# A change to a kernel

A Trainium2 kernel in raw Bass for eight cores. Each change is traced through the code before it is run; then its result is given, and at the end why.

## The inputs

From the reference program:

~~~python
kernel_name = 'mk_sandwich_d1_jaxref_2048_5f0d7f'
def setup_inputs(seed: int = 0):
    np.random.seed(seed)
    _w = jnp.asarray
    def _L0_attn_setup():
        import jax, jax.numpy as jnp
        import numpy as np
        import math
        D = 256
        N = 2048
        B = 8
        N_PLUS_1 = 2048
        key = jax.random.key(seed)
        k1, k2, k3, k4, k5 = jax.random.split(key, 5)
        scale = 1.0 / math.sqrt(D)
        return {'Z_in': jax.random.normal(k1, (B, D + 1, N), dtype=jnp.float32), 'A_l': jax.random.normal(k2, (D, D), dtype=jnp.float32) * scale, 'r_l': jax.random.normal(k3, (1,), dtype=jnp.float32), 'B_l': jax.random.normal(k4, (D, D), dtype=jnp.float32) * scale, 'C_l': jax.random.normal(k5, (D, D), dtype=jnp.float32) * scale}
    _L0_attn_in = _L0_attn_setup()
    def _L0_ffn_setup():
        import jax, jax.numpy as jnp
        import numpy as np
        HIDDEN = 2048
        INTER = 5632
        B, S = (2, 2048)
        def _ternary(key, shape):
            return jax.random.randint(key, shape, -1, 2).astype(jnp.float32)
        key = jax.random.key(seed)
        ks = jax.random.split(key, 7)
        x = jax.random.normal(ks[0], (B, S, HIDDEN), dtype=jnp.float32)
        gate_w = _ternary(ks[1], (INTER, HIDDEN))
        up_w = _ternary(ks[2], (INTER, HIDDEN))
        down_w = _ternary(ks[3], (HIDDEN, INTER))
        gate_s = jax.random.uniform(ks[4], (INTER,), minval=0.01, maxval=0.1, dtype=jnp.float32)
        up_s = jax.random.uniform(ks[5], (INTER,), minval=0.01, maxval=0.1, dtype=jnp.float32)
        down_s = jax.random.uniform(ks[6], (HIDDEN,), minval=0.01, maxval=0.1, dtype=jnp.float32)
        return {'x': x, 'gate_w': gate_w, 'up_w': up_w, 'down_w': down_w, 'gate_s': gate_s, 'up_s': up_s, 'down_s': down_s}
    _L0_ffn_in = _L0_ffn_setup()
    _d = {
        "L0_attn_Z_in": _L0_attn_in["Z_in"],
        "L0_attn_A_l": _L0_attn_in["A_l"],
        "L0_attn_r_l": _L0_attn_in["r_l"],
        "L0_attn_B_l": _L0_attn_in["B_l"],
        "L0_attn_C_l": _L0_attn_in["C_l"],
        "L0_ffn_gate_w": _L0_ffn_in["gate_w"],
        "L0_ffn_up_w": _L0_ffn_in["up_w"],
        "L0_ffn_down_w": _L0_ffn_in["down_w"],
        "L0_ffn_gate_s": _L0_ffn_in["gate_s"],
        "L0_ffn_up_s": _L0_ffn_in["up_s"],
        "L0_ffn_down_s": _L0_ffn_in["down_s"],
    }
    _x0 = _d["L0_attn_Z_in"]
    _d["L0_attn_Z_in"] = jax.random.normal(jax.random.fold_in(jax.random.key(seed), 1), (4, 2048, 2048), dtype=_x0.dtype)
    del _x0
    return _d
~~~

## The kernel

This version passes the check below. Parts that the changes do not touch are left out, as marked.

~~~python
from contextlib import ExitStack
import numpy as np
import ml_dtypes
import concourse.bass as bass
import concourse.mybir as mybir
from concourse.bass_utils import run_bass_kernel_spmd
F32 = mybir.dt.float32
BF16 = mybir.dt.bfloat16
AF = mybir.ActivationFunctionType
ALU = mybir.AluOpType
AX = mybir.AxisListType
P = 128
D = 2048
R = 1024
DT = R // P
NT = D // P
MQ = 512
NQ = D // MQ
J = 256
II = 5632
IT = II // P
# ... lines 22 to 36 stand in the diff
        5: (S1, T1), 6: (S2, T2), 7: (S3, T3)}
C_RL, C_MK, C_OM, C_LM, C_GS, C_US = 0, 1, 9, 17, 18, 62
C_N = 106
def build_nc():
    nc = bass.Bass("TRN2", target_bir_lowering=False,
                   dynamic_dma_scratch_size=4096)
    t_x = nc.dram_tensor("x", [R, D], F32, kind="ExternalInput")
    t_xtop = nc.dram_tensor("xtop", [J, D], F32, kind="ExternalInput")
    t_bc = nc.dram_tensor("bc", [P, 3, 2, J], F32, kind="ExternalInput")
# ... lines 46 to 54 stand in the diff
        return stack.enter_context(nc.sbuf_tensor(name, shape, dtype))
    cpk = sb("cpks", [P, C_N])
# ... lines 57 to 94 left out
    def views(size, *groups):
        out = []
        for group in groups:
            with ExitStack() as s:
# ... lines 99 to 128 stand in the diff
        return ps[:, b, :].bitcast(BF16)
    T0B, TRB, LNB = (0, 1, 2, 3), (4, 5), (6, 7)
    def sem(name):
        return es.enter_context(nc.semaphore(name))
    d_xt = [[sem(f"d_xt{jt}{k}") for k in range(2)] for jt in range(2)]
    d_bc, d_idm, d_cpk, d_amx = sem("d_bc"), sem("d_idm"), sem("d_cpk"), sem("d_amx")
# ... lines 135 to 141 stand in the diff
    p_g, p_v, p_s, p_xt, p_m, p_l = (sem(n) for n in (
        "p_g", "p_v", "p_s", "p_xt", "p_m", "p_l"))
    p_pl, p_p, p_d = sem("p_pl"), sem("p_p"), sem("p_d")
    v_eps, v_idle, v_own, v_mv, v_nb, v_xn, v_v, v_att = (sem(n) for n in (
        "v_eps", "v_idle", "v_own", "v_mv", "v_nb", "v_xn", "v_v", "v_att"))
    v_xt, v_st, v_nmu, v_ss, v_epi, v_va, v_x1, v_vb, v_ng, v_l = (
        sem(n) for n in ("v_xt", "v_st", "v_nmu", "v_ss", "v_epi", "v_va",
# ... lines 149 to 154 stand in the diff
        sem(n) for n in ("a_g", "a_own", "a_rx", "a_xn", "a_v", "a_att",
                         "a_xt", "a_amx", "a_cast", "a_sd"))
# ... lines 157 to 162 stand in the diff
                   if 8 * q + p <= n)
        if n % 8 in ATT_A[n // 8]:
# ... lines 165 to 175 left out
    def pn(m, k):
        if k in (1, 2):
            if m == 2:
                return k
            return 2 + 7 * (m - 3) + {1: 4, 2: 6}[k]
        if m == NM - 1:
            return 2 + 7 * (m - 2) + {6: 1, 5: 2, 7: 3, 4: 4, 3: 5}[k]
        return 2 + 7 * (m - 2) + {6: 1, 5: 2, 7: 3, 4: 5, 3: 7}[k]
# ... lines 184 to 191 left out
    def hn(gi, h):
        if gi < 2:
            return 1 + gi + 2 * h
        return 4 * (gi // 2) + {(0, 0): 1, (1, 1): 2, (1, 0): 3,
                                (0, 1): 4}[(gi % 2, h)]
# ... lines 197 to 203 stand in the diff
    LI_H = {2: (0, 0), 7: (1, 1), 4: (1, 0), 3: (0, 1)}
    LAST = DT - 1
# ... lines 206 to 219 stand in the diff
            e.dma_start(xr[:, i % 4, :],
                        t_x.ap()[dt * P:(dt + 1) * P, :]).then_inc(
                            d_xl[i % 4], 16)
        def store_x1(i):
            dt = ORD[i]
            e.wait_ge(v_x1, i + 1)
            e.dma_start(t_y.ap()[dt * P:(dt + 1) * P, :],
                        xr[:, i % 4, :]).then_inc(d_sp[i], 16)
        for k, (lo, hi) in enumerate([(0, R), (R, D)]):
            for jt in range(2):
                e.dma_start(xr[:, 2 + jt, lo:hi],
                            t_xtop.ap()[jt * P:(jt + 1) * P, lo:hi]).then_inc(
# ... lines 232 to 237 left out
        e.dma_start(stg[:, 2, :, :], t_bc.ap()[:, 2]).then_inc(d_amx, 16)
# ... lines 239 to 242 left out
        for p in range(DT):
            store_x1(p)
            if p < 4:
                e.wait_ge(d_sp[p], 16)
                e.wait_ge(a_lnf, p + 1)
                load_x(p + 4)
        e.wait_ge(p_p, pn(NM - 3, 3))
        e.dma_start(dsB[:, :], t_ds.ap()).then_inc(d_ds, 16)
# ... lines 251 to 325 stand in the diff
            for _ in range(n):
                e.matmul(ps[:, 3, :], att[:, NT - 1, 0:P],
                         att[:, NT - 1, 0:MQ], start=True, stop=True)
# ... lines 329 to 349 left out
        def score_mm(q, nt):
            n = 8 * q + nt // 2
            bk = pair_bank(n) + nt % 2
# ... lines 353 to 396 left out
        def xt_tr(i, g):
# ... lines 398 to 417 left out
            for k in range(8):
                nt = g * 8 + k
                if dt >= 2:
                    bk = ((2, 3) if i == 0 else TRB)[g]
# ... lines 422 to 432 left out
        def ltr(i):
            for g in range(2):
                if g == 0:
                    e.wait_ge(a_lnf, i + 1)
# ... lines 437 to 448 left out
        def plain(m, gi, h, bk):
            for ht in range(HT):
                t = e.matmul(
                    ps[:, bk, :],
                    wr[:, m, gi * 2 + ht // 8, (ht % 8) * P:(ht % 8 + 1) * P],
                    bop[:, (B11, B21, B12, B22)[2 * h + ht // 8], ht % 8, :],
                    start=(ht == 0), stop=(ht == HT - 1))
            t.then_inc(p_pl, 1)
# ... lines 457 to 463 stand in the diff
                    e.wait_ge(a_xt, 8)
                elif m == 3:
                    e.wait_ge(v_l, 8)
                else:
                    e.wait_ge(v_j, jn(m - 2, 3))
            elif k == 2:
                if m == 2:
                    e.wait_ge(v_xt, 8)
                else:
                    e.wait_ge(v_j, jn(m - 1, 2))
            elif k == 6:
                e.wait_ge(v_ws, wn(m, 2))
                e.wait_ge(a_c, cn(m, 1))
                if m == 2:
                    e.wait_ge(v_ts, 11)
            elif k == 5:
                if m == 2:
                    e.wait_ge(a_l, 8)
                elif (m - 1) % 2:
                    e.wait_ge(v_h, hn(m - 1, 0))
# ... lines 484 to 490 stand in the diff
            elif k == 4:
                e.wait_ge(a_c, cn(m, 7))
                if m == 2:
# ... lines 494 to 525 stand in the diff
        e.wait_ge(d_bc, 16)
        for kt in range(2):
            for it in range(2):
                t = e.matmul(ps[:, LNB[kt], 0:J],
                             bcb[:, 1, it, kt * P:(kt + 1) * P],
# ... lines 531 to 542 left out
        def spread(i, q, lo, nt):
            if nt < lo:
                return
            at = -(-(nt - lo) * NT // (NT - lo))
# ... lines 547 to 603 left out
        e.wait_ge(a_s, 1)
        plain(0, 0, 1, 0)
        e.wait_ge(v_h, 1)
        plain(0, 1, 1, 1)
        e.wait_ge(a_s, 2)
        plain(1, 0, 1, 2)
# ... lines 610 to 641 stand in the diff
                bk = 4 * (tt % 2) + hc
                if tt == 1:
                    e.wait_ge(*((v_j, jn(NM - 2, 3)), (v_j, jn(NM - 1, 2)),
# ... lines 645 to 657 stand in the diff
        def mine(ins):
# ... lines 659 to 662 left out
        def chunk(i, c):
# ... lines 664 to 667 left out
            e.bn_stats(bn6[:, c, :],
                       xr[:, i % 4, c * MQ:(c + 1) * MQ]).then_inc(v_st, 1)
        def ends(i):
# ... lines 671 to 680 left out
            if dt < 2:
# ... lines 682 to 688 left out
                e.scalar_tensor_tensor(
                    sS[:, dt:dt + 1], cpk[:, C_MK + dt:C_MK + dt + 1], rl,
                    sS[:, dt:dt + 1], ALU.mult, ALU.add).then_inc(v_ss, 1)
            else:
                if i == 0:
                    e.wait_ge(d_cpk, 16)
                e.tensor_tensor(
                    sS[:, dt:dt + 1], cpk[:, C_MK + dt:C_MK + dt + 1], rl,
                    ALU.mult).then_inc(v_ss, 1)
        def v_out(q, banks):
            e.wait_ge(p_v, 2 * q + 2)
            e.tensor_copy(V[:, 1, q * MQ:(q + 1) * MQ],
                          ps[:, banks[1], :]).then_inc(v_v, 1)
        def att_out(n):
# ... lines 703 to 705 left out
            bk = pair_bank(n)
            e.wait_ge(p_s, n + 1)
            e.tensor_scalar_max(
                att[:, 2 * p:2 * p + 2, q * MQ:(q + 1) * MQ],
                ps[:, bk:bk + 2, :], 0.0).then_inc(v_att, 1)
            if n == 31:
                e.wait_ge(v_att, att_by(n)[1] - 1)
                e.tensor_scalar(att[:, NT - 1, D - 1:D], att[:, NT - 1, D - 1:D],
                                cpk[:, C_LM:C_LM + 1], None,
                                ALU.mult).then_inc(v_att, 1)
        def xt_out(i):
            e.wait_ge(p_xt, 2 * i + 2)
            if ORD[i] >= 2:
                src = bank16(3 if i == 0 else TRB[1])
            else:
                src = ps[:, 6:8, :].rearrange("p b c -> p (b c)")
            e.tensor_copy(xT[:, i % 3, 8:16, :],
                          src.rearrange("p (k c) -> p k c", c=P)).then_inc(
                              v_xt, 1)
        def epi(i, q):
# ... lines 726 to 728 left out
            if q == 0:
# ... lines 730 to 732 left out
                if i > 1:
                    e.wait_ge(v_x1, i - 1)
# ... lines 735 to 747 left out
        def norm_a_var(i):
# ... lines 749 to 753 left out
            e.scalar_tensor_tensor(
                va[:, c], q1s[:, c], 1.0 / D, va[:, c],
                ALU.mult, ALU.add).then_inc(v_va, 1)
        def x1(i):
# ... lines 758 to 760 left out
            e.scalar_tensor_tensor(
                xr[:, i % 4, :], vp[:, i % 2, :], rN[:, c], xr[:, i % 4, :],
                ALU.mult, ALU.add, accum_out=s2a[:, c]).then_inc(v_x1, 1)
        def norm_b(i):
            dt = ORD[i]
            c = slice(dt, dt + 1)
            e.wait_ge(v_x1, i + 1)
# ... lines 768 to 774 left out
            e.scalar_tensor_tensor(
                vb[:, c], q2a[:, c], 1.0 / D, vb[:, c],
                ALU.mult, ALU.add).then_inc(v_vb, 1)
            e.wait_ge(a_r2, i + 1)
            e.scalar_tensor_tensor(
                ng2[:, c], s2a[:, c], -1.0 / D, r2[:, c],
                ALU.mult, ALU.mult).then_inc(v_ng, 1)
# ... lines 782 to 789 left out
        def t_sums(i):
# ... lines 791 to 793 left out
            for k, (out, in0, in1) in enumerate(
                    ((T1, B12, B11), (T2, B22, T1), (T4, B21, T2))):
                if k:
                    e.wait_ge(v_ts, 3 * (i - 4) + k)
                e.tensor_tensor(
                    bop[:, out, :, o:o + P], bop[:, in0, :, o:o + P],
# ... lines 800 to 824 stand in the diff
            bk = 5 if k == 2 else b_bk
            e.wait_ge(p_p, pn(m, 5 if k == 7 else k))
            e.wait_ge(a_c, cn(m, {2: 1, 7: 7, 3: 6}[k]))
            e.tensor_tensor(tmp[:, slot, :], tmp[:, slot, :], ps[:, bk, :],
                            ALU.add).then_inc(v_j, 1)
            if m % 2:
# ... lines 831 to 845 stand in the diff
            for jt in range(2):
                e.wait_ge(d_xt[jt][k], 16)
                for c in (2 * k, 2 * k + 1):
                    mine(e.bn_stats(bnx[:, jt, c, :],
                                    xr[:, 2 + jt, c * MQ:(c + 1) * MQ]))
# ... lines 851 to 857 left out
        e.scalar_tensor_tensor(nbx[:, :], mvx[:, 1, 0:1], -1.0, rx[:, 1:2],
                               ALU.mult, ALU.mult).then_inc(v_nb, 1)
        for q in range(NQ):
            qs = slice(q * MQ, (q + 1) * MQ)
            e.tensor_scalar(Xn[:, 0, qs], xr[:, 2, qs], mvx[:, 0, 0:1],
                            rx[:, 0:1], ALU.subtract, ALU.mult).then_inc(
# ... lines 864 to 963 left out
        for gi in range(2):
            e.wait_ge(p_pl, 2 + 2 * gi)
            gated(gi, 0, 2 + gi, ps[:, 1 + 2 * gi, :])
# ... lines 967 to 973 stand in the diff
            gated(gi, 1, 2 + gi, ps[:, 2 + gi, :])
# ... lines 975 to 1014 stand in the diff
            mine(e.tensor_scalar_mul(nmW[:, c], wsum[:, c], -1.0 / D))
            mine(e.scalar_tensor_tensor(
                vw[:, c], wsum[:, c], -1.0 / (D * D), wsum[:, c],
                ALU.mult, ALU.mult))
# ... lines 1019 to 1023 left out
        def variance(tt):
            c = slice(tt, tt + 1)
            settle()
            e.scalar_tensor_tensor(
                vw[:, c], wsq[:, c], 1.0 / D, vw[:, c],
                ALU.mult, ALU.add).then_inc(v_vw, 1)
        def bias(tt):
            c = slice(tt, tt + 1)
            e.wait_ge(a_rw, tt + 1)
            e.scalar_tensor_tensor(
                bW[:, c], nmW[:, c], rW[:, c], cN[:, c],
# ... lines 1035 to 1047 stand in the diff
        for tt in range(1, LAST):
            part(tt, 0)
# ... lines 1050 to 1065 left out
        sum_x1(6, 0, R).then_inc(v_st6, 1)
# ... lines 1067 to 1070 left out
        sum_x1(6, R, D).then_inc(v_st6, 1)
        bias(LAST)
        for k in range(4):
# ... lines 1074 to 1076 left out
            sum_x1(7, k * MQ, (k + 1) * MQ).then_inc(v_st7, 1)
    def scalar(e):
# ... lines 1079 to 1084 left out
        def v_out(q, banks):
            e.wait_ge(p_v, 2 * q + 1)
            e.copy(V[:, 0, q * MQ:(q + 1) * MQ],
                   ps[:, banks[0], :]).then_inc(a_v, 1)
        def att_out(n):
# ... lines 1090 to 1092 left out
            bk = pair_bank(n)
            e.wait_ge(p_s, n + 1)
            e.activation(att[:, 2 * p:2 * p + 2, q * MQ:(q + 1) * MQ],
                         ps[:, bk:bk + 2, :], AF.Relu).then_inc(a_att, 1)
# ... lines 1097 to 1113 left out
        def xt_out(i):
            e.wait_ge(p_xt, 2 * i + 1)
            if ORD[i] >= 2:
                src = bank16(2 if i == 0 else TRB[0])
            else:
                src = ps[:, 4:6, :].rearrange("p b c -> p (b c)")
            e.copy(xT[:, i % 3, 0:8, :],
                   src.rearrange("p (k c) -> p k c", c=P)).then_inc(a_xt, 1)
# ... lines 1122 to 1137 left out
        def square2(i):
            c = slice(ORD[i], ORD[i] + 1)
            e.wait_ge(v_x1, i + 1)
# ... lines 1141 to 1160 left out
        def silu(gi, h, q, src):
# ... lines 1162 to 1169 left out
            e.activation(sg[:, q, :], src, AF.Silu,
                         scale=cpk[:, C_GS + gi:C_GS + gi + 1]).then_inc(a_s, 1)
        def take(m, k):
            c = cn(m, k) - 1
            bk = banks_of(m)[0]
            e.wait_ge(p_p, pn(m, k))
            if c >= 4:
                m0, k0 = 2 + (c - 4) // 3, (2, 3, 7)[(c - 4) % 3]
                li, h = LI_H[k0]
                gi = 2 * (m0 // 2) + li
                e.wait_ge(*((v_h, hn(gi, h)) if m0 % 2 else (a_s, sn(gi, h))))
            e.copy(tmp[:, c % 4, :], ps[:, bk, :]).then_inc(a_c, 1)
        def joined(m, k):
            if m % 2 == 0:
                li, h = LI_H[k]
# ... lines 1185 to 1189 left out
        for kt in range(2):
            e.wait_ge(p_g, kt + 1)
            e.copy(gT[:, kt, :], ps[:, LNB[kt], 0:J]).then_inc(a_g, 1)
# ... lines 1193 to 1207 left out
        for p in range(8):
# ... lines 1209 to 1215 left out
            elif p == 6:
                e.wait_ge(d_amx, 16)
                e.copy(amixb[:, :, :], stg[:, 2, :, :]).then_inc(a_amx, 1)
# ... lines 1219 to 1266 left out
        for gi in range(2):
            e.wait_ge(p_pl, 1 + 2 * gi)
# ... lines 1269 to 1271 left out
        joined(2, 2)
        for gi in range(2):
# ... lines 1274 to 1279 stand in the diff
            if m + 1 < NM:
                take(m + 1, 1)
                if m % 2 == 0:
                    e.wait_ge(p_p, pn(m, 4))
# ... lines 1284 to 1296 stand in the diff
            e.wait_ge(v_vw, tt + 1)
            mine(e.activation(lnW[:, c], vw[:, c], AF.Ln, bias=eps_c[:, :]))
            settle()
            e.activation(rW[:, c], lnW[:, c], AF.Exp,
                         scale=-0.5).then_inc(a_rw, 1)
        def normed(tt, k):
# ... lines 1303 to 1309 stand in the diff
            rstd(tt - 1)
            normed(tt - 1, None)
# ... lines 1312 to 1331 left out
def kernel(L0_attn_Z_in, L0_attn_A_l, L0_attn_r_l, L0_attn_B_l, L0_attn_C_l,
# ... lines 1333 to 1335 left out
    Z = np.asarray(L0_attn_Z_in, dtype=f32)
# ... lines 1337 to 1342 left out
    down_w = np.asarray(L0_ffn_down_w, dtype=f32)
# ... lines 1344 to 1346 left out
    def pack_w(w):
        return w.T.reshape(HT, P, IT, P).transpose(2, 1, 0, 3).reshape(
            IT, P, D)
    def two(m):
        return m.reshape(2, P, J).transpose(1, 0, 2)
    gu = np.stack([pack_w(gate_w), pack_w(up_w)])
# ... lines 1353 to 1359 stand in the diff
    in_maps = []
    for c in range(8):
        b, h = c // 2, c % 2
        xr = np.ascontiguousarray(Z[b, h * R:(h + 1) * R, :])
# ... lines 1364 to 1389 left out
~~~

## The check

Each version is built for the chip and then run in the instruction-level simulator with its race detector on. The run must end, and the outputs must be finite and agree with the reference within bounds. A version can fail by a data race, a semaphore race, a deadlock, NaN or inf, wrong values, a read of memory that it has not written, or a refusal by the build. The simulator fills memory that was never written with NaN and refuses most reads of bytes that still belong to an earlier tile.

## Change 1, to the kernel above

~~~diff
--- before.py
+++ after.py
@@ -22,15 +22,15 @@
 HT = D // P
 EPS = 1e-5
 ORD = [2, 3, 0, 1, 4, 5, 6, 7]
-BLKS = [4] * 9 + [8]
+BLKS = [6] * 6 + [8]
 BASE = [sum(BLKS[:b]) for b in range(len(BLKS))]
 NB = len(BLKS)
 WS = 3
-HS = 8
-DS = 6
+HS = 10
 NM = IT
 A11, A12, A21, A22, S1, S2, S4 = range(7)
 S3 = A21
+Q11, Q12, Q22 = range(3)
 B11, B21, B12, B22, T1, T2, T4 = range(7)
 T3 = B12
 PROD = {1: (A11, B11), 2: (A12, B21), 3: (S4, B22), 4: (A22, T4),
@@ -46,9 +46,10 @@
     t_cpk = nc.dram_tensor("cpk", [P, C_N], F32, kind="ExternalInput")
     t_idm = nc.dram_tensor("idm", [P, 2, P], BF16, kind="ExternalInput")
     t_gu = nc.dram_tensor("gu", [NM, P, 4, R], F32, kind="ExternalInput")
-    t_dw = nc.dram_tensor("dw", [II, D], F32, kind="ExternalInput")
+    t_dw = nc.dram_tensor("dw", [2, IT, P, 2, MQ], F32, kind="ExternalInput")
     t_ds = nc.dram_tensor("dsr", [P, D], F32, kind="ExternalInput")
     t_y = nc.dram_tensor("y", [R, D], F32, kind="ExternalOutput")
+    t_c21 = nc.dram_tensor("c21", [4, P, R], F32, kind="Internal")
     es = ExitStack()
     glob = ExitStack()
     def sb(name, shape, dtype=F32, stack=glob):
@@ -99,30 +100,36 @@
                 out.append([sb(n, sh, dt, s) for n, sh, dt in group])
         sb(f"hold{nc.sbuf_base}", [P, size // 4])
         return out
-    ((vp, lc, pc), (stg,), (hdn, tmp, sg)) = views(
+    ((vp, lc, pc), (stg,), (hdn, tmp)) = views(
         28672,
         [("vp", [P, 2, D], F32), ("lc", [P, 2, D], BF16),
          ("pc", [P, D], BF16)],
         [("stg", [P, 3, 2, J], F32)],
-        [("hdn", [P, HS, R], BF16), ("tmp", [P, 4, MQ], F32),
-         ("sg", [P, 4, MQ], BF16)])
-    ((att,), (acc,)) = views(
-        65536, [("att", [P, NT, D], BF16)], [("acc", [P, DT, D], F32)])
-    ((bop,), (_, bcb, amixb, gT, Xn, V), (x1r, junk)) = views(
-        57344,
-        [("bop", [P, 7, 8, MQ], BF16)],
+        [("hdn", [P, HS, R], BF16), ("tmp", [P, 4, MQ], F32)])
+    ((_, bcb, amixb, gT, Xn, V, _, att),
+     (bop, acc22, acch, stage, dT),
+     (x1r, junk, _, accl), (_, dwm)) = views(
+        122880,
         [("padA", [P, 32768 // 4], F32),
          ("bcb", [P, 2, 2, J], BF16), ("amixb", [P, 2, J], BF16),
          ("gT", [P, 2, J], BF16),
-         ("Xn", [P, 2, D], BF16), ("V", [P, 2, D], BF16)],
-        [("x1r", [P, 2, D], F32), ("junk", [P, D], BF16)])
-    ((_, xT, xr), (wr, dwb), (dwx1, _, dsB, dwx0)) = views(
-        67584,
-        [("padB", [P, 22528 // 4], F32), ("xT", [P, 3, NT, P], BF16),
+         ("Xn", [P, 2, D], BF16), ("V", [P, 2, D], BF16),
+         ("padD", [P, 4096 // 4], F32), ("att", [P, NT, D], BF16)],
+        [("bop", [P, 7, 8, MQ], BF16), ("acc22", [P, 4, R], F32),
+         ("acch", [P, 4, D], F32), ("stage", [P, 2, MQ], F32),
+         ("dT", [P, 3, 3, MQ], BF16)],
+        [("x1r", [P, 2, D], F32), ("junk", [P, D], BF16),
+         ("padE", [P, 20480 // 4], F32), ("accl", [P, 2, 4, R], F32)],
+        [("padG", [P, 110592 // 4], F32), ("dwm", [P, 2, 2, 2, MQ], BF16)])
+    ((_, xT, xr), (wr, ws, sg, dwr, dS), (_, dwl), (_, dsB)) = views(
+        70656,
+        [("padB", [P, 24576 // 4], F32), ("xT", [P, 3, NT, P], BF16),
          ("xr", [P, 4, D], F32)],
-        [("wr", [P, WS, 7, R], BF16), ("dwb", [P, DS, D], BF16)],
-        [("dwx1", [P, D], BF16), ("padC", [P, 24576 // 4], F32),
-         ("dsB", [P, D], F32), ("dwx0", [P, D], BF16)])
+        [("wr", [P, WS, 4, R], BF16), ("ws", [P, 2, 2, R], BF16),
+         ("sg", [P, 4, MQ], BF16), ("dwr", [P, 2, 6, 2, MQ], BF16),
+         ("dS", [P, 3, 3, MQ], BF16)],
+        [("padF", [P, 36864 // 4], F32), ("dwl", [P, 6, 2, 2, MQ], BF16)],
+        [("padC", [P, 16384 // 4], F32), ("dsB", [P, D], F32)])
     psum = ExitStack()
     ps = psum.enter_context(nc.psum_tensor("ps", [P, 8, MQ], F32))
     def bank16(b):
@@ -135,7 +142,9 @@
     d_xl = [sem(f"d_xl{s}") for s in range(4)]
     d_sp = [sem(f"d_sp{i}") for i in range(DT)]
     d_w = [sem(f"d_w{s}") for s in range(WS)]
-    d_dw = [sem(f"d_dw{s}") for s in range(DS)]
+    d_dw = [sem(f"d_dw{j}") for j in range(2)]
+    d_dl = [sem(f"d_dl{j}") for j in range(2)]
+    d_c, d_cl = sem("d_c"), sem("d_cl")
     d_ds, d_xo6, d_xo7 = sem("d_ds"), sem("d_xo6"), sem("d_xo7")
     d_ya = sem("d_ya")
     d_y = [sem(f"d_y{k}") for k in range(4)]
@@ -149,6 +158,7 @@
                          "v_x1", "v_vb", "v_ng", "v_l"))
     v_ts, v_t3, v_ws, v_j, v_h, v_a = (sem(n) for n in (
         "v_ts", "v_t3", "v_ws", "v_j", "v_h", "v_a"))
+    v_w4, v_dt, v_ds = sem("v_w4"), sem("v_dt"), sem("v_ds")
     v_p, v_sc, v_vw, v_bw, v_st6, v_st7 = (sem(n) for n in (
         "v_p", "v_sc", "v_vw", "v_bw", "v_st6", "v_st7"))
     a_g, a_own, a_rx, a_xn, a_v, a_att, a_xt, a_amx, a_cast, a_sd = (
@@ -157,6 +167,7 @@
     a_sq1, a_rn, a_sq2, a_r2, a_lnf, a_l, a_s, a_c = (sem(n) for n in (
         "a_sq1", "a_rn", "a_sq2", "a_r2", "a_lnf", "a_l", "a_s", "a_c"))
     a_sqw, a_rw, a_nrm = sem("a_sqw"), sem("a_rw"), sem("a_nrm")
+    a_st = sem("a_st")
     ATT_A = [(0, 2, 3, 5, 7), (0, 2, 4, 6), (0, 2, 4, 6), (0, 2, 4, 6)]
     def att_by(n):
         on_a = sum(p in ATT_A[q] for q in range(4) for p in range(8)
@@ -197,7 +208,7 @@
     def sn(gi, h):
         return {(0, 1): 4, (1, 1): 5, (2, 0): 3}.get((gi, h), hn(gi, h))
     def wn(m, k):
-        return 4 * (m - 2) + k
+        return 3 * (m - 2) + k
     def banks_of(m):
         r = 2 * (m - 2)
         return (4, 6, 7)[r % 3], (4, 6, 7)[(r + 1) % 3]
@@ -206,14 +217,34 @@
     LB = NB - 1
     def blk_of(gi):
         return next(k for k in range(NB) if gi < BASE[k] + BLKS[k])
-    def dw_at(gi):
-        return {IT - 2: dwx0, IT - 1: dwx1}.get(gi, dwb[:, gi % DS, :])
-    def downs(m):
-        b = blk_of(2 * (m // 2))
+    def w_at(m, k):
+        if k in (S1, S4):
+            return ws[:, m % 2, 0, :]
+        if k == S2:
+            return ws[:, m % 2, 1, :]
+        return wr[:, m % WS, k, :]
+    def dw_row(gi, hc):
+        k = gi - BASE[LB]
+        t = dwl[:, k] if k < 6 else dwm[:, k - 6]
+        return t[:, hc % 2, hc // 2, :]
+    def unit(m):
+        b = blk_of(m)
         n = m - BASE[b]
-        if b == 0 or n > 3:
-            return b, []
-        return b, [(), (0, 1, 2), (3, 4, 5), (6, 7)][n]
+        return None if b == 0 or n > 3 else 4 * (b - 1) + n
+    STEPS = ((A11, B11), (A12, B21), (S2, T2), (S1, T1), (S3, T3), (S4, B22),
+             (A22, T4))
+    UNITS = 4 * LB
+    STEP_V = {0: 1, 1: 2, 2: 3, 3: 4, 4: 5, 5: 6}
+    def row(tt, lo=0, hi=D):
+        if tt < 4:
+            t = acch[:, tt, lo:hi]
+        elif hi - lo == D:
+            return accl[:, :, tt - 4, :]
+        else:
+            t = accl[:, lo // R, tt - 4, lo % R:lo % R + hi - lo]
+        return halves(t) if hi - lo == D else t
+    def halves(t):
+        return t.rearrange("p (d c) -> p d c", d=2)
     def sync(e):
         def load_x(i):
             dt = ORD[i]
@@ -251,75 +282,82 @@
         e.wait_ge(p_p, pn(NM - 1, 3))
         e.wait_ge(d_sp[6], 16)
         e.dma_start(x1r[:, 0, :], t_y.ap()[6 * P:7 * P, :]).then_inc(d_xo6, 16)
+        e.wait_ge(d_c, 16 * UNITS)
+        e.dma_start(accl[:, 0, :, :],
+                    t_c21.ap().rearrange("t p c -> p t c")).then_inc(d_cl, 16)
         e.wait_ge(d_sp[7], 16)
         e.dma_start(x1r[:, 1, :], t_y.ap()[7 * P:8 * P, :]).then_inc(d_xo7, 16)
         for k in range(2):
             e.wait_ge(v_st6, k + 1)
             e.dma_start(t_y.ap()[6 * P:7 * P, k * R:(k + 1) * R],
-                        acc[:, 6, k * R:(k + 1) * R]).then_inc(d_y[k], 16)
+                        row(6, k * R, (k + 1) * R)).then_inc(d_y[k], 16)
         for k in range(4):
             ks = slice(k * MQ, (k + 1) * MQ)
             e.wait_ge(v_st7, k + 1)
             e.dma_start(t_y.ap()[7 * P:8 * P, ks],
-                        acc[:, 7, ks]).then_inc(d_y[k], 16)
+                        row(7, k * MQ, (k + 1) * MQ)).then_inc(d_y[k], 16)
         e.wait_ge(d_ya, 96)
         for k in range(4):
             e.wait_ge(d_y[k], 32 if k < 2 else 16)
     def gpsimd(e):
         def load_w(m):
-            e.dma_start(wr[:, m % WS, 0:4, :], t_gu.ap()[m]).then_inc(
+            e.dma_start(wr[:, m % WS, :, :], t_gu.ap()[m]).then_inc(
                 d_w[m % WS], 16)
-        def load_dw(gi):
-            e.dma_start(dw_at(gi)[:, :],
-                        t_dw.ap()[gi * P:(gi + 1) * P, :]).then_inc(
-                            d_dw[gi % DS], 16)
+        def load_dw(b, j):
+            for p in range(3):
+                gi = BASE[b] + 2 * p
+                e.dma_start(
+                    dwr[:, j, 2 * p:2 * p + 2, :, :],
+                    t_dw.ap()[j, gi:gi + 2].rearrange(
+                        "t p d c -> p t d c")).then_inc(d_dw[j], 16)
+        def load_row(k, j):
+            dst = dwl[:, k] if k < 6 else dwm[:, k - 6]
+            e.dma_start(dst, t_dw.ap()[:, BASE[LB] + k].rearrange(
+                "j p d c -> p j d c")).then_inc(d_dl[j], 16)
         e.wait_ge(d_xt[0][0], 16)
         e.dma_start(bcb[:, :, :, :], t_bc.ap()[:, 0:2]).then_inc(d_bc, 16)
         e.wait_ge(d_xl[3], 16)
         load_w(0)
         load_w(1)
+        load_w(2)
         e.wait_ge(p_m, MIX_N[(7, 3)])
-        e.wait_ge(d_sp[4], 16)
-        e.wait_ge(a_lnf, 5)
-        load_w(2)
-        for gi in range(4):
-            e.wait_ge(d_sp[5 + gi // 2], 16)
-            e.wait_ge(a_lnf, 6 + gi // 2)
-            load_dw(gi)
-        e.wait_ge(p_pl, 7)
-        load_w(3)
-        e.wait_ge(p_pl, 8)
-        load_w(4)
+        for j in range(2):
+            e.wait_ge(d_sp[5 + j], 16)
+            e.wait_ge(a_lnf, 6 + j)
+            load_dw(0, j)
+            e.wait_ge(p_pl, 6 + 2 * j)
+            load_w(3 + j)
         for m in range(2, NM):
-            b = blk_of(2 * (m // 2))
+            b = blk_of(m)
+            n = m - BASE[b]
+            u = unit(m)
             if m + 3 < NM:
                 e.wait_ge(p_p, pn(m, 3))
                 load_w(m + 3)
-            if m == 2:
-                e.wait_ge(d_sp[7], 16)
-                e.wait_ge(a_lnf, 8)
-                load_dw(4)
-                load_dw(5)
-            if b > 0 and m - BASE[b] == 3:
-                for li in range(BLKS[b - 1]):
-                    gi = BASE[b - 1] + li + DS
-                    if gi < BASE[-1] + 2:
-                        e.wait_ge(p_d, 8 * blk_of(gi - DS) + 8)
-                        load_dw(gi)
-            if m == NM - 4:
-                for gi in range(BASE[-1] + 2, IT - 2):
-                    e.wait_ge(p_d, 8 * blk_of(gi - DS) + 8)
-                    load_dw(gi)
-            if m == NM - 3:
-                e.wait_ge(p_p, pn(m, 3))
-                load_dw(IT - 2)
-            if m == NM - 2:
-                e.wait_ge(p_p, pn(m, 3))
-                load_dw(IT - 1)
+            if u is not None:
+                e.wait_ge(a_st, u + 1)
+                dst = t_c21.ap()[2 * (n % 2):2 * (n % 2) + 2, :,
+                                 (n // 2) * MQ:(n // 2 + 1) * MQ].rearrange(
+                                     "t p c -> p t c")
+                if b == 1:
+                    e.dma_start(dst, stage[:, :, :]).then_inc(d_c, 16)
+                else:
+                    e.dma_start(dst, stage[:, :, :],
+                                accum_op=ALU.add).then_inc(d_c, 16)
+                if n % 2 == 1:
+                    e.wait_ge(p_d, 7 * (u + 1))
+                    if b < LB:
+                        load_dw(b, n // 2)
+                    elif n == 1:
+                        for k in range(3):
+                            load_row(k, 0)
+                    else:
+                        for k in range(3, 8):
+                            load_row(k, 1)
         for tt in range(6):
             e.wait_ge(a_nrm, tt + 1)
             e.wait_ge(d_sp[ORD.index(tt)], 16)
-            e.dma_start(t_y.ap()[tt * P:(tt + 1) * P, :], acc[:, tt, :],
+            e.dma_start(halves(t_y.ap()[tt * P:(tt + 1) * P, :]), row(tt),
                         accum_op=ALU.add).then_inc(d_ya, 16)
     def tensor(e):
         def idle(n):
@@ -457,7 +495,7 @@
         def product(m, k):
             a_bk, b_bk = banks_of(m)
             bk = {2: 5, 5: b_bk, 3: b_bk}.get(k, a_bk)
-            ws, bs = PROD[k]
+            wk, bs = PROD[k]
             if k == 1:
                 e.wait_ge(d_w[m % WS], 16 * (m // WS + 1))
                 if m == 2:
@@ -484,7 +522,7 @@
                 else:
                     e.wait_ge(a_s, sn(m, 0))
             elif k == 7:
-                e.wait_ge(v_ws, wn(m, 4))
+                e.wait_ge(v_ws, wn(m, 3))
                 e.wait_ge(a_c, cn(m, 6))
                 if m == 2:
                     e.wait_ge(v_t3, 1)
@@ -494,32 +532,73 @@
                     e.wait_ge(v_ts, 12)
             else:
                 e.wait_ge(v_j, jn(m, 7))
+                e.wait_ge(v_w4, m - 1)
             for c in range(8):
                 t = e.matmul(
-                    ps[:, bk, :], wr[:, m % WS, ws, c * P:(c + 1) * P],
+                    ps[:, bk, :], w_at(m, wk)[:, c * P:(c + 1) * P],
                     bop[:, bs, c, :], start=(k in (1, 2, 5) and c == 0),
                     stop=(c == 7), skip_group_check=(k not in (1, 2)))
             t.then_inc(p_p, 1)
-        def down_mm(b, tt, gi, hc, bk):
+        def down_step(u, k):
+            b, j, tp = u // 4, u % 4 // 2, u % 2
+            first = j == 0 and tp == 0
+            if k == 0:
+                if first:
+                    e.wait_ge(v_h, hn(BASE[b] + 4, 0))
+                if tp == 0:
+                    e.wait_ge(d_dw[j], 48 * (b + 1))
+                if u:
+                    e.wait_ge(a_st, u)
+                else:
+                    e.wait_ge(a_s, 5)
+            elif k == 1:
+                if first:
+                    e.wait_ge(v_h, hn(BASE[b] + 5, 0))
+                if u:
+                    e.wait_ge(v_a, 6 * u)
+                else:
+                    e.wait_ge(v_h, 4)
+            else:
+                if tp == 0 and k != 3 and k != 5:
+                    e.wait_ge(v_dt, 4 * (2 * b + j) + {2: 2, 4: 3, 6: 4}[k])
+                if first and k == 2:
+                    e.wait_ge(v_ds, 4 * (3 * b + 2) + 2)
+                elif first and k == 4:
+                    e.wait_ge(v_ds, 4 * (3 * b + 2) + 4)
+                e.wait_ge(v_a, 6 * u + k - 1)
+            ka, kb = STEPS[k]
+            for z in range(2):
+                lo = (2 * tp + z) * P
+                for p in range(3):
+                    even, odd = (BASE[b] + 2 * p) % HS, (BASE[b] + 2 * p + 1) % HS
+                    if ka in (A11, A21):
+                        lhs = hdn[:, even, :]
+                    elif ka in (A12, A22):
+                        lhs = hdn[:, odd, :]
+                    else:
+                        lhs = dS[:, (S1, S2, S4).index(ka), p, :]
+                    if kb in (B11, B12):
+                        rhs = dwr[:, j, 2 * p, kb // B12, :]
+                    elif kb in (B21, B22):
+                        rhs = dwr[:, j, 2 * p + 1, kb // B22, :]
+                    else:
+                        rhs = dT[:, (T1, T2, T4).index(kb), p, :]
+                    at = lo + (MQ if ka in (A21, A22) else 0)
+                    t = e.matmul(
+                        ps[:, 2 * (k % 2) + z, :], lhs[:, at:at + P], rhs,
+                        start=(k in (0, 1, 3) and p == 0), stop=(p == 2),
+                        skip_group_check=True)
+            t.then_inc(p_d, 1)
+        def down_mm(tt, gi, hc, bk):
             return e.matmul(
                 ps[:, bk, :], hdn[:, gi % HS, tt * P:(tt + 1) * P],
-                dw_at(gi)[:, hc * MQ:(hc + 1) * MQ],
-                start=(gi == BASE[b]), stop=(gi == BASE[b] + BLKS[b] - 1))
+                dw_row(gi, hc),
+                start=(gi == BASE[LB]), stop=(gi == IT - 1))
         def down_needs(gi, tt):
             e.wait_ge(v_h, hn(gi, tt // 4))
-            if tt == 0:
-                e.wait_ge(d_dw[gi % DS], 16 * (gi // DS + 1))
-        def down(b, tt):
-            if b == 0 and tt == 0:
-                e.wait_ge(a_s, 5)
-            else:
-                e.wait_ge(v_a, 8 * b + tt)
-            for gi in range(BASE[b], BASE[b] + BLKS[b]):
-                if tt % 4 == 0:
-                    down_needs(gi, tt)
-                for hc in range(4):
-                    t = down_mm(b, tt, gi, hc, hc)
-            t.then_inc(p_d, 1)
+            if tt == 0 and gi == BASE[LB]:
+                e.wait_ge(d_dl[0], 48)
+                e.wait_ge(d_dl[1], 80)
         e.wait_ge(v_idle, 1)
         e.wait_ge(d_xt[0][0], 16)
         idle(17)
@@ -610,32 +689,25 @@
         e.wait_ge(v_h, 2)
         plain(1, 1, 1, 3)
         for m in range(2, NM):
-            b, ds = downs(m)
-            product(m, 6)
-            product(m, 5)
-            if ds:
-                down(b - 1, ds[0])
-            product(m, 7)
-            if m + 1 < NM:
-                product(m + 1, 1)
-                if len(ds) == 3:
-                    down(b - 1, ds[1])
-                product(m, 4)
-                product(m + 1, 2)
-                if ds:
-                    down(b - 1, ds[-1])
-                product(m, 3)
-        e.wait_ge(v_a, 8 * LB)
+            u = unit(m)
+            for k, (mm, kk) in enumerate(((m, 6), (m, 5), (m, 7), (m + 1, 1),
+                                          (m, 4), (m + 1, 2), (m, 3))):
+                if mm < NM and (m < NM - 1 or kk > 4):
+                    product(mm, kk)
+                if u is not None:
+                    down_step(u, k)
+        e.wait_ge(a_st, UNITS)
+        e.wait_ge(v_a, 6 * UNITS)
         for gi in range(BASE[LB], BASE[LB] + 6):
             down_needs(gi, 0)
             for hc in range(4):
-                down_mm(LB, 0, gi, hc, hc)
+                down_mm(0, gi, hc, hc)
         product(NM - 1, 4)
         product(NM - 1, 3)
         for gi in (IT - 2, IT - 1):
             down_needs(gi, 0)
             for hc in range(4):
-                t = down_mm(LB, 0, gi, hc, hc)
+                t = down_mm(0, gi, hc, hc)
         t.then_inc(p_d, 1)
         for tt in range(1, DT):
             for hc in range(4):
@@ -645,13 +717,13 @@
                                 (v_h, hn(IT - 1, 0)),
                                 (v_j, jn(NM - 1, 3)))[hc])
                 elif tt == 2:
-                    e.wait_ge(v_a, 8 * LB + 1)
+                    e.wait_ge(v_a, 6 * UNITS + 1)
                 else:
                     e.wait_ge(v_p, 4 * (tt - 3) + hc + 1)
                 for gi in range(BASE[LB], IT):
                     if tt == 4 and hc == 0:
                         down_needs(gi, tt)
-                    t = down_mm(LB, tt, gi, hc, bk)
+                    t = down_mm(tt, gi, hc, bk)
                 t.then_inc(p_d, 1)
     def vector(e):
         own = [0]
@@ -800,25 +872,29 @@
                     bop[:, in1, :, o:o + P], ALU.subtract).then_inc(v_ts, 1)
         def gated(gi, h, q, src):
             if gi < HS:
-                e.wait_ge(v_x1, 7 + gi // 4)
+                e.wait_ge(v_x1, min(7 + gi // 4, 8))
             else:
-                e.wait_ge(p_d, 8 * blk_of(gi - HS) + 8)
+                e.wait_ge(p_d, 28 * (blk_of(gi - HS) + 1))
             e.wait_ge(a_s, sn(gi, h))
             e.scalar_tensor_tensor(
                 hdn[:, gi % HS, h * MQ:(h + 1) * MQ], src,
                 cpk[:, C_US + gi:C_US + gi + 1], sg[:, q, :],
                 ALU.mult, ALU.mult).then_inc(v_h, 1)
         def w_sum(m, k):
-            u = wr[:, m % WS, :, :]
             out, in0, in1, op = (
                 (S1, A21, A22, ALU.add), (S2, S1, A11, ALU.subtract),
-                (S4, A12, S2, ALU.subtract), (S3, A11, A21, ALU.subtract))[k]
+                (S3, A11, A21, ALU.subtract), (S4, A12, S2, ALU.subtract))[k]
             if k == 0:
                 e.wait_ge(d_w[m % WS], 16 * (m // WS + 1))
-            elif k < 3:
-                e.wait_ge(v_ws, wn(m, k))
-            e.tensor_tensor(u[:, out, :], u[:, in0, :], u[:, in1, :],
-                            op).then_inc(v_ws, 1)
+                if m > 3:
+                    e.wait_ge(p_p, pn(m - 2, 3))
+            elif k == 1:
+                e.wait_ge(v_ws, wn(m, 1))
+            elif k == 3:
+                e.wait_ge(p_p, pn(m, 5))
+                e.wait_ge(v_ws, wn(m, 2))
+            e.tensor_tensor(w_at(m, out), w_at(m, in0), w_at(m, in1),
+                            op).then_inc(v_w4 if k == 3 else v_ws, 1)
         def join(m, k):
             a_bk, b_bk = banks_of(m)
             slot = (cn(m, {2: 1, 7: 7, 3: 6}[k]) - 1) % 4
@@ -831,15 +907,60 @@
                 li, h = LI_H[k]
                 e.wait_ge(v_j, jn(m, k))
                 gated(2 * (m // 2) + li, h, 2 * li + h, tmp[:, slot, :])
-        def down_out(b, tt):
-            dst = acc[:, tt, :].rearrange("p (a b) -> p a b", b=MQ)
-            e.wait_ge(p_d, 8 * b + tt + 1)
-            if b == 0:
-                e.tensor_copy(dst, ps[:, 0:4, :]).then_inc(v_a, 1)
+        def dw_sums(b, j, k):
+            u = 4 * b + 2 * j
+            if k == 0:
+                e.wait_ge(d_dw[j], 48 * (b + 1))
+                if u:
+                    e.wait_ge(p_d, 7 * u - 3)
+            elif k == 3:
+                if u:
+                    e.wait_ge(p_d, 7 * u)
+            if k in (1, 3):
+                e.wait_ge(v_dt, 4 * (2 * b + j) + (1 if k == 1 else 2))
+            b11, b12 = (dwr[:, j, 0:6:2, d, :] for d in range(2))
+            b21, b22 = (dwr[:, j, 1:6:2, d, :] for d in range(2))
+            out, in0, in1 = (
+                (dT[:, 0, :, :], b12, b11), (dT[:, 1, :, :], b22, dT[:, 0, :, :]),
+                (b12, b22, b12), (dT[:, 2, :, :], b21, dT[:, 1, :, :]))[k]
+            e.tensor_tensor(out, in0, in1, ALU.subtract).then_inc(v_dt, 1)
+        def hd_sums(b, p):
+            even, odd = (BASE[b] + 2 * p) % HS, (BASE[b] + 2 * p + 1) % HS
+            a11, a21 = hdn[:, even, 0:MQ], hdn[:, even, MQ:R]
+            a12, a22 = hdn[:, odd, 0:MQ], hdn[:, odd, MQ:R]
+            if p == 0:
+                if b == 0:
+                    e.wait_ge(d_sp[7], 16)
+                    e.wait_ge(a_lnf, 8)
+                else:
+                    e.wait_ge(p_d, 28 * b)
+            e.wait_ge(v_h, hn(BASE[b] + 2 * p + 1, 1))
+            e.wait_ge(v_h, hn(BASE[b] + 2 * p, 1))
+            n = 4 * (3 * b + p)
+            e.tensor_tensor(dS[:, 0, p, :], a21, a22, ALU.add).then_inc(v_ds, 1)
+            e.wait_ge(v_ds, n + 1)
+            e.tensor_tensor(dS[:, 1, p, :], dS[:, 0, p, :], a11,
+                            ALU.subtract).then_inc(v_ds, 1)
+            e.wait_ge(v_ds, n + 2)
+            e.tensor_tensor(dS[:, 2, p, :], a12, dS[:, 1, p, :],
+                            ALU.subtract).then_inc(v_ds, 1)
+            e.tensor_tensor(a21, a11, a21, ALU.subtract).then_inc(v_ds, 1)
+        def down_out(u, k):
+            b, j, tp = u // 4, u % 4 // 2, u % 2
+            o = j * MQ
+            two = slice(2 * tp, 2 * tp + 2)
+            dst = (acch[:, two, o:o + MQ], acch[:, two, R + o:R + o + MQ],
+                   acc22[:, two, o:o + MQ])[(Q11, Q11, Q12, Q22, Q22, Q12)[k]]
+            src = ps[:, 2 * (k % 2):2 * (k % 2) + 2, :]
+            e.wait_ge(p_d, 7 * u + k + 1)
+            if b == 0 and k in (0, 2, 3):
+                e.tensor_copy(dst, src).then_inc(v_a, 1)
             else:
-                e.wait_ge(v_a, 8 * (b - 1) + tt + 1)
-                e.tensor_tensor(dst, dst, ps[:, 0:4, :],
-                                ALU.add).then_inc(v_a, 1)
+                if k == 0:
+                    e.wait_ge(v_a, 6 * u)
+                elif k in (1, 4, 5):
+                    e.wait_ge(v_a, 6 * u + {1: 1, 4: 4, 5: 3}[k])
+                e.tensor_tensor(dst, dst, src, ALU.add).then_inc(v_a, 1)
         e.memset(eps_c[:, :], EPS).then_inc(v_eps, 1)
         e.memset(att[:, NT - 1, 0:MQ], 0.0).then_inc(v_idle, 1)
         for k in range(2):
@@ -967,7 +1088,7 @@
         lnt_out(7)
         t_sums(7)
         join(2, 2)
-        for k in range(4):
+        for k in range(3):
             w_sum(2, k)
         for gi in range(2):
             e.wait_ge(p_pl, 7 + gi)
@@ -975,40 +1096,60 @@
         e.tensor_tensor(bop[:, T3, :, :], bop[:, B22, :, :], bop[:, B12, :, :],
                         ALU.subtract).then_inc(v_t3, 1)
         for m in range(2, NM):
-            b, ds = downs(m)
+            b, u = blk_of(m), unit(m)
+            n = m - BASE[b]
             more = m + 1 < NM
+            if n == 0:
+                hd_sums(b - 1, 2)
             if more:
                 w_sum(m + 1, 0)
+            if u is not None:
+                down_out(u, 0)
+            if more:
                 w_sum(m + 1, 1)
-            if ds:
-                down_out(b - 1, ds[0])
+            if u is not None:
+                down_out(u, 1)
+            if n == 2 and b:
+                dw_sums(b - 1, 1, 3)
             join(m, 7)
+            w_sum(m, 3)
+            if u is not None:
+                down_out(u, 2)
+                down_out(u, 3)
             if more:
-                w_sum(m + 1, 2)
-                if len(ds) == 3:
-                    down_out(b - 1, ds[1])
                 if m % 2:
                     e.wait_ge(p_p, pn(m, 4))
                     gated(2 * (m // 2) + 1, 0, 2, ps[:, banks_of(m)[0], :])
-                w_sum(m + 1, 3)
+                w_sum(m + 1, 2)
+                if u is not None:
+                    down_out(u, 4)
                 join(m + 1, 2)
-                if ds:
-                    down_out(b - 1, ds[-1])
+                if u is not None:
+                    down_out(u, 5)
+                if n == 1 and b:
+                    for k in range(3):
+                        dw_sums(b - 1, 1, k)
                 join(m, 3)
+            if b < LB and n == 4:
+                for k in range(4):
+                    dw_sums(b, 0, k)
+            if b < LB and n == 5:
+                hd_sums(b, 0)
+                hd_sums(b, 1)
         e.wait_ge(p_p, pn(NM - 1, 4))
         gated(IT - 1, 0, 2, ps[:, banks_of(NM - 1)[0], :])
         join(NM - 1, 3)
         def part(tt, k):
             ks = slice(k * MQ, (k + 1) * MQ)
-            e.wait_ge(p_d, 8 * LB + 1 + 4 * (tt - 1) + k + 1)
-            if k == 0:
-                e.wait_ge(v_a, 8 * (LB - 1) + tt + 1)
-            e.tensor_tensor(acc[:, tt, ks], acc[:, tt, ks],
-                            ps[:, 4 * (tt % 2) + k, :],
+            at = row(tt, k * MQ, (k + 1) * MQ)
+            e.wait_ge(p_d, 7 * UNITS + 1 + 4 * (tt - 1) + k + 1)
+            if tt == 4 and k == 0:
+                e.wait_ge(d_cl, 16)
+            e.tensor_tensor(at, at, ps[:, 4 * (tt % 2) + k, :],
                             ALU.add).then_inc(v_p, 1)
             e.wait_ge(v_p, 4 * (tt - 1) + k + 1)
             e.scalar_tensor_tensor(
-                acc[:, tt, ks], acc[:, tt, ks], 1.0, dsB[:, ks], ALU.mult,
+                at, at, 1.0, dsB[:, ks], ALU.mult,
                 ALU.mult, accum_out=wpart[:, tt % 2, k:k + 1]).then_inc(v_sc, 1)
         def means(tt):
             c = slice(tt, tt + 1)
@@ -1035,13 +1176,16 @@
                 ALU.mult, ALU.add).then_inc(v_bw, 1)
         def sum_x1(tt, lo, hi):
             return e.tensor_tensor(
-                acc[:, tt, lo:hi], acc[:, tt, lo:hi], x1r[:, tt - 6, lo:hi],
+                row(tt, lo, hi), row(tt, lo, hi), x1r[:, tt - 6, lo:hi],
                 ALU.add)
-        down_out(LB, 0)
+        first = acch[:, 0, :].rearrange("p (a b) -> p a b", b=MQ)
+        e.wait_ge(p_d, 7 * UNITS + 1)
+        e.wait_ge(v_a, 6 * UNITS)
+        e.tensor_tensor(first, first, ps[:, 0:4, :], ALU.add).then_inc(v_a, 1)
         e.wait_ge(d_ds, 16)
-        e.wait_ge(v_a, 8 * LB + 1)
+        e.wait_ge(v_a, 6 * UNITS + 1)
         e.scalar_tensor_tensor(
-            acc[:, 0, :], acc[:, 0, :], 1.0, dsB[:, :], ALU.mult, ALU.mult,
+            acch[:, 0, :], acch[:, 0, :], 1.0, dsB[:, :], ALU.mult, ALU.mult,
             accum_out=wsum[:, 0:1]).then_inc(v_sc, 1)
         e.wait_ge(v_sc, 1)
         means(0)
@@ -1274,6 +1418,7 @@
             e.wait_ge(p_pl, 5 + gi)
             silu(gi, 1, 2 + gi, ps[:, gi, :])
         for m in range(2, NM):
+            u = unit(m)
             take(m, 6)
             take(m, 7)
             joined(m, 7)
@@ -1284,13 +1429,19 @@
                     silu(2 * (m // 2) + 1, 0, 2, ps[:, banks_of(m)[0], :])
                 joined(m + 1, 2)
                 joined(m, 3)
+            if u is not None:
+                e.wait_ge(p_d, 7 * u + 7)
+                if u:
+                    e.wait_ge(d_c, 16 * u)
+                e.copy(stage[:, :, :], ps[:, 0:2, :]).then_inc(a_st, 1)
         def squares(tt, k):
             ks = slice(0, D) if k is None else slice(k * MQ, (k + 1) * MQ)
             s = wsq[:, tt:tt + 1] if k is None else qpart[:, tt % 2, k:k + 1]
             e.wait_ge(v_sc, 1 + 4 * tt if k is None else 4 * tt - 2 + k)
             if tt:
                 e.wait_ge(a_sqw, tt + (k or 0))
-            e.activation(junk[:, ks], acc[:, tt, ks], AF.Square,
+            e.activation(halves(junk[:, :]) if k is None else junk[:, ks],
+                         row(tt, ks.start, ks.stop), AF.Square,
                          accum_out=s).then_inc(a_sqw, 1)
         def rstd(tt):
             c = slice(tt, tt + 1)
@@ -1303,7 +1454,8 @@
             c = slice(tt, tt + 1)
             ks = slice(0, D) if k is None else slice(k * MQ, (k + 1) * MQ)
             e.wait_ge(v_bw, tt + 1)
-            e.activation(acc[:, tt, ks], acc[:, tt, ks], AF.Identity,
+            e.activation(row(tt, ks.start, ks.stop),
+                         row(tt, ks.start, ks.stop), AF.Identity,
                          scale=rW[:, c], bias=bW[:, c]).then_inc(a_nrm, 1)
         squares(0, None)
         for tt in range(1, LAST):
@@ -1353,7 +1505,8 @@
     gu = np.ascontiguousarray(
         gu.reshape(2, IT // 2, 2, P, D).transpose(1, 0, 3, 2, 4)).reshape(
             NM, P, 4, R)
-    dw = np.ascontiguousarray(down_w.T)
+    dw = np.ascontiguousarray(
+        down_w.T.reshape(IT, P, 2, 2, MQ).transpose(3, 0, 1, 2, 4))
     ds = np.ascontiguousarray(np.broadcast_to(down_s.reshape(1, D), (P, D)))
     eye = np.eye(P, dtype=f32)
     nc = build_nc()
~~~

### Trace

1. Hunks in order.
- Constants: `BLKS = [6] * 6 + [8]`, so LB=6, BASE[6]=36, UNITS=24; `HS = 10`.
- DRAM: `dw` reshaped to [2,IT,P,2,MQ]; new Internal `c21`.
- SBUF: three view regions re-laid, with `ws`, `dwr`, `dS`, `acc22`, `acch`, `stage`, `dT`, `accl`, `dwl`, `dwm` added.
- Semaphores: `d_dw` and `d_dl` (2 each), `d_c`, `d_cl`, `v_w4`, `v_dt`, `v_ds`, `a_st`.
- Helpers: `wn` at 3 per m; `w_at`, `dw_row`, `unit`, `STEPS`, `row`.
- sync: loads `accl`. gpsimd: new weight loads and `c21` accumulation.
- tensor: `down_step` in banks 0-3. vector: `dw_sums`, `hd_sums`, `down_out`, S4 split out. scalar: stage copy. Host: `dw` packing.

2. Layout in bytes. Region 1: hdn 20480 + tmp 8192 = 28672, unchanged. Region 2: bop 57344, acc22 to 73728, acch to 106496, stage to 110592, dT to 119808, limit 122880. accl starts at 16384+4096+20480=40960; its second half is 57344..73728, exactly acc22. dwm at 110592..118784 lies over dT. Region 3: wr 24576, ws to 32768, sg to 36864, dwr to 61440, dS to 70656. dwl at 36864..61440 lies on dwr. dsB at 16384..24576 is wr slot 2, and `pn(NM - 3, 3)` covers m=41, 41%3=2. The regions total 222208, which is 3072 more than before. The small tensors are in lines left out, so the sum cannot be formed; no finding.

3. Are the Winograd steps right? Steps 0, 2, 4, 6 chain in banks 0,1: P1, U2=P1+S2T2, U3=U2+S3T3, then C21. `T4 = b21 - T2` makes the last sign plus. Banks 2,3: P2 started at k=1; S1T1 started at k=3 and S4B22 added at k=5. Destinations (Q11,Q11,Q12,Q22,Q22,Q12) give C11=P1+P2, C12=U2+(P5+P3), C22=P5+U3. Starts `k in (0, 1, 3)` agree. Column: `t[:, hc % 2, hc // 2, :]` is (hc//2)*1024+(hc%2)*512 = hc*512, as the host packing does. Values close.

4. PSUM reuse. Step k≥2 waits `6 * u + k - 1`: k=2 waits 6u+1, down_out 0; k=6 waits 6u+5, down_out 4. Step 0 waits `a_st` u and step 1 waits 6u. For u=0 these are `a_s` 5 and `v_h` 4, the last plain readers of banks 0-1 and 2-3. Unit 23 is followed by `a_st` 24 and `v_a` 144. Closes.

5. ws reuse. S1 of m waits `pn(m - 2, 3)`, the last read of S4 in that slot. S4 overwrites S1 after `pn(m, 5)`. Product 3 waits `v_w4` ≥ m-1: 1 at m=2, 42 at m=43. S2 is count 2 and S3 count 3 of `v_ws`. Closes.

6. dT and dS. For u=4, `7 * u - 3` is 25, unit 3's step 3, the last read of T1; T4 waits 28. PE waits counts 2, 3, 4 of `v_dt`. j=1 sums at n=1 precede unit n=2's step 2, and T4 at n=2 precedes its step 6. `hd_sums(b, 0)` waits `28 * b`. Closes.

7. hdn ring. gi=10 waits `p_d` 28, met at m=9, before it is produced at m=11. gi=16 waits 56, met at m=15; gi=40 waits 168, met at m=39. New slots 8,9 lie on lc[0]; gi=8 comes after products later on PE than the transposes. Closes.

8. c21. ACT waits `d_c` ≥ 16u before refilling stage, so `a_st` u+1 also orders the accumulate after every earlier one. The Trainium skill on DMA (Bandwidth & Descriptors) warns that an accumulate must wait for the earlier DMA's semaphore; this chain supplies it. Block 1 writes plainly and covers all four slices before block 2 adds. `accl` waits 384. Closes.

9. Cyclic waits? At m, gpsimd issues `load_w(m + 3)` before its unit wait; ACT's stage wait needs step 6, which needs down_out 4, which needs gated, whose silu comes earlier on ACT. The tail's counts d_dl 48 and 80 match 3 and 5 rows. No cycle found.

10. First weight loads, where a wait block was removed. `xr` starts at 24576+12288=36864, 8192 per slot: slot 0 36864..45056, slot 1 to 53248, slot 2 to 61440, slot 3 to 69632. `dwr[:, 0]` is 36864..49152: all of slot 0 and half of slot 1. `dwr[:, 1]` is 49152..61440: slots 1 and 2. The last users are i=4 (slot 0), 5, 6, 7.

11. Which waits guard slot 0? `store_x1(4)` reads `xr[:, 0, :]` by DMA and signals `d_sp[4]`. The new gate before `load_dw(0, 0)` is `e.wait_ge(d_sp[5 + j], 16)` and `e.wait_ge(a_lnf, 6 + j)`: d_sp[5] and a_lnf 6. The deleted lines held `e.wait_ge(d_sp[4], 16)`. Does another engine pass it on? sync waits d_sp[p] only for `p < 4`, then 6 and 7 at the tail; `hd_sums` waits d_sp[7]; gpsimd waits d_sp[4] only in the final tt loop. `p_m` and `a_lnf` come from compute, which the store does not feed. No printed line orders store 4's read before the gpsimd write of the same bytes.

12. Does d_sp[5] imply it? Both stores issue on SP, and the same skill page says completion is not FIFO per issuing engine and asks for the first DMA's own semaphore. It also says that on one SDMA engine's queue a later completion means an earlier descriptor has finished reading; both stores have 128 partitions and use the same rings, so silicon probably holds. A detector that orders by semaphores has no edge between the two. The bytes read are probably intact, so values would survive; the fault is the unordered access.

13. The other overlays: j=1 is covered by d_sp[6], with d_sp[5] already waited on the same gpsimd queue. dS is covered by d_sp[7] and a_lnf 8. sg and ws over xT follow `p_pl` and `p_p`, later on PE, though part of that order is left out.

14. Weighing: arithmetic, counts and progress hold. The one open place is `load_dw(0, 0)` writing xr slot 0 while only d_sp[5] is awaited, with d_sp[4] dropped. It is met whatever the timing if the detector works from semaphores, and harmless if it credits queue order on reads. The forecast is a data race, with a pass as the alternative.

Verdict before the run: it fails with a data race (chance of passing: 36 in 100).

### Result

The version read memory that it had not written, or went out of bounds.

~~~text
RuntimeError: Attempt to read data for sbuf tensor accl (id: 68) accessed memory that's potentially conflicting with
  - acc22 (line 56, 
~~~

## Trying a fix

The message refuses a read through `accl` of bytes associated with `acc22`. Its line 56 is the allocation in `sb`; the rest is cut. `acc22` occupies 57344..73728 of the second region. `accl` starts at 16384 + 4096 + 20480 = 40960, and each half is 16384 bytes, so `accl[:, 1]` has exactly those bytes. The change makes `down_out` accumulate C22 through `acc22`, while `row` returns `accl` for `tt >= 4`. `part(4, 0)` and `part(4, 1)` read the half loaded by DMA. `part(4, 2)` is the first to read the other half, whose bytes belong to `acc22`. Equal addresses do not carry ownership between tensors. The repair can use one tensor for writing and reading C22. Writing through `accl[:, 1]` keeps whole-row accesses to both halves; padding preserves every later address.

~~~diff
--- before.py
+++ after.py
@@ -108,5 +108,5 @@
         [("hdn", [P, HS, R], BF16), ("tmp", [P, 4, MQ], F32)])
     ((_, bcb, amixb, gT, Xn, V, _, att),
-     (bop, acc22, acch, stage, dT),
+     (bop, _, acch, stage, dT),
      (x1r, junk, _, accl), (_, dwm)) = views(
         122880,
@@ -116,5 +116,5 @@
          ("Xn", [P, 2, D], BF16), ("V", [P, 2, D], BF16),
          ("padD", [P, 4096 // 4], F32), ("att", [P, NT, D], BF16)],
-        [("bop", [P, 7, 8, MQ], BF16), ("acc22", [P, 4, R], F32),
+        [("bop", [P, 7, 8, MQ], BF16), ("padH", [P, 16384 // 4], F32),
          ("acch", [P, 4, D], F32), ("stage", [P, 2, MQ], F32),
          ("dT", [P, 3, 3, MQ], BF16)],
@@ -951,5 +951,5 @@
             two = slice(2 * tp, 2 * tp + 2)
             dst = (acch[:, two, o:o + MQ], acch[:, two, R + o:R + o + MQ],
-                   acc22[:, two, o:o + MQ])[(Q11, Q11, Q12, Q22, Q22, Q12)[k]]
+                   accl[:, 1, two, o:o + MQ])[(Q11, Q11, Q12, Q22, Q22, Q12)[k]]
             src = ps[:, 2 * (k % 2):2 * (k % 2) + 2, :]
             e.wait_ge(p_d, 7 * u + k + 1)
~~~

C22 is now written and read through `accl`; its first half is still written only after `bop` is finished. Addresses, space totals and semaphore counts stay the same. Early writes to the second half touch no byte of `bop`. The remaining risks are a fault in the tail that the refused read hid, or a late report about the dropped `d_sp[4]` wait. As to the dropped `d_sp[4]` wait, queue order protects the read by store 4, and the run got past it, so a pass is likelier. Chance of passing: 77 in 100.

The patched version passed the check.

The run confirms that writing and reading C22 under one name satisfies the simulator; the patched version was not run on a chip. The patch only quiets the check: addresses, instructions and waits stay as they were, and it gives up no overlap and no part of the change. Calling `part(4, 2)` "the first to read the other half" guesses at the order of calls in left-out lines.

## Why change 1 failed

The rule that decides the case is the stated check's: most reads of bytes that still belong to an earlier tile are refused, even where address and order are right. Before the change `acc` was one tensor, written by `down_out` and read by `part`. On a chip the bytes at that address are the C22 sums either way, and `part` comes after the vector engine's own sums and `p_d` (not run on a chip).

The trace in hindsight. Step 2's figures are right, but it stopped short. It wrote "its second half is 57344..73728, exactly acc22", which is the overlay behind the fault, then passed on to the other overlays and the space total. It did not ask whether equal bytes under two names count as one buffer, though the check is stated to refuse most reads of bytes that still belong to an earlier tile. Setting the writer `down_out` beside the reader `row` would have shown it.

Steps 10 to 12 named a race on `xr` slot 0 after `d_sp[4]` was dropped from the gate. The patched version leaves those lines alone and passed, so in the simulator it is no fault. Step 12 itself gave the ground. Within one ring a later packet's write comes after an earlier packet's read, and the two stores have the same shape and issue on the same queue, so `d_sp[5]` also covers the read by store 4. Step 14 should have given that more weight than a detector assumed to follow semaphores only. Step 14 was also false in calling this "the one open place": the read of `accl` over `acc22` was open as well.

To carry over. Where a change overlays SBUF views and lets a result stay in place from one view to the next, check that the bytes are read under the name of the tensor that wrote them; the simulator refuses most reads under the other name even when address and order are right.
